# A change to a kernel

A Trainium2 kernel in Tile. Each change is traced through the code before it is run; then its result is given, and at the end why.

## The inputs

From the reference program:

~~~python
kernel_name = 'mk_gnn_preln_d1_gnn_r8_fca230'
_drawn_inputs = setup_inputs
def setup_inputs(seed: int=0):
    np.random.seed(seed)
    _w = jnp.asarray
    def _rec_inputs():
        import jax
        import jax.numpy as jnp
        _gk = jax.random.key(seed)
        x = -0.000202 + 1 * jax.random.normal(jax.random.fold_in(_gk, 1), (6250, 64), jnp.float32)
        _s = jax.random.randint(jax.random.fold_in(_gk, 2), (100000,), 0, 6250, jnp.int32)
        _d = jax.random.randint(jax.random.fold_in(_gk, 3), (100000,), 0, 6250, jnp.int32)
        _loop = jnp.arange(6250, dtype=jnp.int32)
        src = jnp.concatenate([_s, _d, _loop])
        dst = jnp.concatenate([_d, _s, _loop])
        _o = jnp.argsort(dst, stable=True)
        src = src[_o]
        dst = dst[_o]
        edge_attr_64 = -5.16925e-05 + 1.00005 * jax.random.normal(jax.random.fold_in(_gk, 11), (206250, 64), jnp.float32)
        return (x, src, dst, edge_attr_64)
    x, src, dst, edge_attr_64 = _rec_inputs()
    def _L0_gnn_setup():
        import jax, jax.numpy as jnp
        import numpy as np
        N_NODES = 12500
        N_EDGES = 200000
        D = 64
        key = jax.random.key(seed)
        ks = jax.random.split(key, 7)
        x = jax.random.normal(ks[0], (N_NODES, D), dtype=jnp.float32)
        edge_index = jax.random.randint(ks[1], (2, N_EDGES), 0, N_NODES, dtype=jnp.int64)
        edge_attr = jax.random.normal(ks[2], (N_EDGES, D), dtype=jnp.float32)
        s = 1.0 / np.sqrt(D)
        W1 = jax.random.normal(ks[3], (D, D), dtype=jnp.float32) * s
        b1 = jnp.zeros((D,), dtype=jnp.float32)
        W2 = jax.random.normal(ks[4], (D, D), dtype=jnp.float32) * s
        b2 = jnp.zeros((D,), dtype=jnp.float32)
        return {'x': x, 'edge_index': edge_index, 'edge_attr': edge_attr, 'W1': W1, 'b1': b1, 'W2': W2, 'b2': b2}
    _L0_gnn_all = _L0_gnn_setup()
    _L0_gnn_in = {k: v for k, v in _L0_gnn_all.items() if k in ('W1', 'b1', 'W2', 'b2')}
    del _L0_gnn_all
    return {'x': x, 'src': src, 'dst': dst, 'edge_attr_64': edge_attr_64, 'L0_gnn_W1': _L0_gnn_in['W1'], 'L0_gnn_b1': _L0_gnn_in['b1'], 'L0_gnn_W2': _L0_gnn_in['W2'], 'L0_gnn_b2': _L0_gnn_in['b2']}
def setup_inputs(seed=0):
    import zlib
    import numpy as np
    out = dict(_drawn_inputs(seed))
    spreads = {'L0_gnn_b1': (0.0, 0.8), 'L0_gnn_b2': (0.0, 0.8)}
    factors = {}
    for name, (base, spread) in spreads.items():
        noise = np.random.default_rng([zlib.crc32(name.encode()), seed]).standard_normal(out[name].shape)
        drawn = base * np.exp(spread * noise) if base else spread * noise
        out[name] = jnp.asarray(drawn.astype(out[name].dtype))
    for name, factor in factors.items():
        out[name] = (out[name] * factor).astype(out[name].dtype)
    return out
~~~

## The kernel

This version passes the check below.

~~~python
from contextlib import ExitStack
import concourse.bass as bass
import concourse.tile as tile
from concourse import mybir
from concourse.bass import ds
from concourse.masks import make_identity
from concourse._compat import with_exitstack
F32 = mybir.dt.float32
I32 = mybir.dt.int32
I16 = mybir.dt.int16
BF16 = mybir.dt.bfloat16
F16 = mybir.dt.float16
AF = mybir.ActivationFunctionType
ALU = mybir.AluOpType
AX = mybir.AxisListType
DVE = mybir.EngineType.DVE
N, E, D = 6250, 206250, 64
P = 128
G = 6
GE = P * G
NG = E // GE
TE = E - NG * GE
TP, TG = 71, 6
assert TP * TG == TE
TJ = 3
TD = TJ * P - (TE - P)
C = NG * G
CT = TJ + 1
CP = C + G
W = 32
WB = 512
R = 4
NB = N // (P * R)
TN = N - NB * P * R
EPS = 1e-5
LOOK = 12
AHEAD = 9
LAG = 2
AB = 4
RV = 16
H = 3
PP, RR = 112, 56
NP = PP * RR
assert (PP - 1) * RR < N <= NP
LASTR = N - (PP - 1) * RR
PARTS, BB = 28, 2
assert PARTS * BB == RR
S = 32
Q = PARTS * S // P
XC = 14
RAW = 5
F0 = RAW
KS = (NG + 1 - F0) // 2
assert F0 + 2 * KS == NG + 1
SETS = 3
assert KS % SETS == 0
NCH = KS // SETS
CC = SETS * 2 * H
ROUND = 1.5 * 2 ** 23
BIAS, STEP = 4096, 512
CHECKS = [NG // 4, NG // 2, 3 * NG // 4, NG - 6]
READY = [min(NG, -(-E * P * R * (c + 1) // (N * GE)) + 1) for c in range(NB)]
@with_exitstack
def kernel_body(
    ctx: ExitStack,
    tc: tile.TileContext,
    x: bass.AP,
    src_main: bass.AP,
    src_tail: bass.AP,
    dst_main: bass.AP,
    dst_tail: bass.AP,
    edge_attr: bass.AP,
    w1: bass.AP,
    b1: bass.AP,
    w2: bass.AP,
    b2: bass.AP,
    out: bass.AP,
):
    nc = tc.nc
    ctx.enter_context(tc.manual_schedule())
    const = ctx.enter_context(tc.tile_pool(name="const", bufs=1))
    edge = ctx.enter_context(tc.tile_pool(name="edge", bufs=LOOK))
    work = ctx.enter_context(tc.tile_pool(name="work", bufs=2))
    rank = ctx.enter_context(tc.tile_pool(name="rank", bufs=2))
    dram = ctx.enter_context(tc.tile_pool(name="dram", bufs=1, space=bass.MemoryType.DRAM))
    psum = ctx.enter_context(tc.tile_pool(name="psum", bufs=2, space=bass.MemoryType.PSUM))
    src_sb = const.tile([P, CP], I32, name="src_sb")
    dst_sb = const.tile([P, CP], I32, name="dst_sb")
    FIRST = (F0 + 2 * 2 * SETS) * G
    nc.sync.dma_start(out=src_sb[:, :FIRST], in_=src_main[:, :FIRST])
    ln_stack = ExitStack()
    lnp = ln_stack.enter_context(tc.tile_pool(name="ln", bufs=2))
    x_sb = lnp.tile([PP, RR, D], F32, name="x_sb", bufs=1)
    eps_sb = const.tile([P, 1], F32, name="eps_sb")
    nc.vector.memset(eps_sb, EPS)
    low = PP // 32 * 32
    nc.vector.memset(x_sb[low:PP, LASTR:].rearrange("p r d -> p (r d)"), 0.0)
    for r in range(0, RR, XC):
        nc.sync.dma_start(
            out=x_sb[:PP - 1, r:r + XC].rearrange("p r d -> p (r d)"),
            in_=x[:(PP - 1) * RR, :].rearrange("(p r) d -> p r d", r=RR)[:, r:r + XC].rearrange("p r d -> p (r d)"),
        )
        if r == 0:
            nc.sync.dma_start(out=x_sb[PP - 1:, :LASTR].rearrange("p r d -> p (r d)"),
                              in_=x[(PP - 1) * RR:, :].rearrange("(p r) d -> p (r d)", r=LASTR))
    nc.scalar.dma_start(out=src_sb[:, FIRST:C], in_=src_main[:, FIRST:])
    warm = const.tile([P, 1], F32, name="warm")
    nc.scalar.activation(warm, eps_sb, AF.Sqrt)
    def tail_load(t_sb, tail):
        flat = tail.rearrange("p j -> (p j)")
        nc.scalar.dma_start(out=t_sb[:, CP - CT:CP - 1], in_=flat[:TJ * P].rearrange("(p j) -> p j", j=TJ))
        nc.scalar.dma_start(out=t_sb[:, CP - 1:], in_=flat[TE - P:].rearrange("(p j) -> p j", j=1))
    nc.vector.memset(src_sb[:, C:CP - CT], 0.0)
    nc.vector.memset(dst_sb[:, C:CP - CT], 0.0)
    tail_load(src_sb, src_tail)
    nc.scalar.dma_start(out=dst_sb[:, :C], in_=dst_main)
    tail_load(dst_sb, dst_tail)
    w1_sb = const.tile([P, D], F32, name="w1_sb")
    w2_sb = const.tile([D, D], F32, name="w2_sb")
    b1_sb = const.tile([D, 1], F32, name="b1_sb")
    b2_sb = const.tile([P, D], F32, name="b2_sb")
    ident = lnp.tile([P, P], F32, name="ident", bufs=1)
    make_identity(nc, ident)
    slots = const.tile([P, WB], F32, name="slots")
    nc.gpsimd.iota(slots, pattern=[[1, WB]], base=1, channel_multiplier=0,
                   allow_small_or_imprecise_dtypes=True)
    ones = const.tile([P, P], F32, name="ones")
    nc.vector.memset(ones, 1.0)
    from0 = const.tile([P, S], F32, name="from0")
    nc.gpsimd.iota(from0, pattern=[[1, S]], base=0, channel_multiplier=0, allow_small_or_imprecise_dtypes=True)
    ident_b = const.tile([P, P], BF16, name="ident_b")
    nc.vector.tensor_copy(ident_b, ident)
    ones_b = const.tile([P, P], BF16, name="ones_b")
    nc.vector.memset(ones_b, 1.0)
    upper = const.tile([P, P], BF16, name="upper")
    nc.gpsimd.affine_select(out=upper, in_=ones_b, compare_op=ALU.is_gt, fill=0.0, base=0,
                            pattern=[[1, P]], channel_multiplier=-1)
    ids = const.tile([P, Q], F32, name="ids")
    for j in range(P // S):
        nc.gpsimd.iota(ids[j * S:(j + 1) * S], pattern=[[STEP * (P // S), Q]], base=BIAS + STEP * j,
                       channel_multiplier=1, allow_small_or_imprecise_dtypes=True)
    nodes_of = const.tile([P, BB], F32, name="nodes_of")
    nc.gpsimd.iota(nodes_of, pattern=[[PP, BB]], base=1, channel_multiplier=1, allow_small_or_imprecise_dtypes=True)
    hp = const.tile([PP, RR, 3, D], BF16, name="hp")
    h_rows = dram.tile([NP, D], F32, name="h_rows")
    z = const.tile([P, N + W], F32, name="z")
    nc.vector.memset(z[D:], 0.0)
    nc.vector.memset(z[:D, N:], 0.0)
    def attr_load(ea, g):
        if g < NG:
            nc.sync.dma_start(out=ea.rearrange("p j d -> p (j d)"),
                              in_=edge_attr[g * GE:(g + 1) * GE, :].rearrange("(p j) d -> p (j d)", j=G))
        else:
            nc.sync.dma_start(out=ea[:, G - CT:G - 1].rearrange("p j d -> p (j d)"),
                              in_=edge_attr[C * P:(C + TJ) * P, :].rearrange("(p j) d -> p (j d)", j=TJ))
            nc.sync.dma_start(out=ea[:, G - 1, :], in_=edge_attr[E - P:, :])
    def gather(xg, idx, n, rows):
        for j in range(n):
            nc.gpsimd.indirect_dma_start(
                out=xg[:, j, :], out_offset=None, in_=rows[:, :],
                in_offset=bass.IndirectOffsetOnAxis(ap=idx[:, j:j + 1], axis=0))
    def first_col(g):
        return 0 if g < NG else G - CT
    def pool_cols(g):
        return G - H if g >= F0 else G
    def load(g):
        ea = edge.tile([P, G, D], F32, name="ea")
        attr_load(ea, g)
        lo, hi = first_col(g), pool_cols(g)
        if g < RAW:
            xg = lnp.tile([P, G, D], F32, name="xr", bufs=RAW)
        else:
            xg = edge.tile([P, G - H, D], F32, name="xg")
        gather(xg[:, lo:], src_sb[:, g * G + lo:g * G + hi], hi - lo, x if g < RAW else h_rows)
        return ea, xg
    def cols_of(g):
        return slice(g * G + first_col(g), (g + 1) * G)
    loaded = [load(g) for g in range(RAW)]
    part = const.tile([P, NCH, CC], BF16, name="part")
    node = const.tile([P, NCH, CC], BF16, name="node")
    code = const.tile([P, NCH, CC], F32, name="code")
    of_part = const.tile([P, PARTS], F32, name="of_part")
    nc.vector.tensor_copy(of_part, from0[:, :PARTS])
    def of_sets(t_sb, c0, c1):
        g0, g1 = F0 + c0 * 2 * SETS, F0 + c1 * 2 * SETS
        return t_sb[:, g0 * G:g1 * G].rearrange("p (g j) -> p g j", j=G)[:, :, G - H:]
    def places(c0, c1):
        n = c1 - c0
        src = of_sets(src_sb, c0, c1)
        at = lambda t: t.rearrange("p c (g j) -> p (c g) j", j=H)
        row = lnp.tile([P, n, CC], F32, name="row", bufs=1)
        off = lnp.tile([P, n, CC], F32, name="off", bufs=1)
        second = lnp.tile([P, n, CC], F32, name="second", bufs=1)
        nc.vector.tensor_scalar(at(row), src, 1.0 / RR, 0.5 / RR - 0.5, op0=ALU.mult, op1=ALU.add)
        nc.vector.tensor_scalar(row, row, ROUND, ROUND - 1.0, op0=ALU.add, op1=ALU.subtract)
        nc.vector.scalar_tensor_tensor(at(off), at(row), float(-RR), src, op0=ALU.mult, op1=ALU.add)
        nc.vector.tensor_scalar(second, off, float(PARTS - RR), None, op0=ALU.is_ge)
        nc.vector.scalar_tensor_tensor(off, second, float(-PARTS), off, op0=ALU.mult, op1=ALU.add)
        nc.vector.scalar_tensor_tensor(node[:, c0:c1], second, float(PP), row, op0=ALU.mult, op1=ALU.add)
        nc.vector.tensor_scalar(part[:, c0:c1], off, float(RR), None, op0=ALU.add)
        nc.vector.tensor_scalar(code[:, c0:c1], off, float(STEP), float(BIAS + STEP * RR), op0=ALU.mult, op1=ALU.add)
    spot_rows = dram.tile([NCH * CC, P], BF16, name="spot_rows")
    ats, counts, marks, holds, ranks, spot_i = {}, {}, {}, {}, {}, {}
    def rank_at(c):
        ats[c] = rank.tile([P, CC, PARTS], BF16, name="at")
        nc.vector.tensor_tensor(ats[c], part[:, c].unsqueeze(2).to_broadcast([P, CC, PARTS]),
                                of_part.unsqueeze(1).to_broadcast([P, CC, PARTS]), ALU.is_equal)
    def rank_count(c):
        before = psum.tile([P, 2 * SETS, H, PARTS], F32, name="rows", bufs=2)
        at = ats[c].rearrange("p (g j) m -> p g j m", j=H)
        nc.tensor.matmul(before, upper, at, start=True, stop=False)
        for d in range(1, H):
            nc.tensor.matmul(before[:, :, d:], ones_b, at[:, :, :H - d], start=False, stop=(d == H - 1))
        counts[c] = before.rearrange("p g j m -> p (g j) m")
    def rank_of(c):
        mine = rank.tile([P, CC, PARTS], F16, name="mine", bufs=1)
        nc.vector.tensor_tensor(mine, counts.pop(c), ats[c], ALU.mult)
        ranks[c] = rank.tile([P, CC], F32, name="rank_of")
        nc.vector.tensor_reduce(ranks[c], mine, AX.X, ALU.add)
        spot_i[c] = rank.tile([P, CC], I16, name="spot_i")
        nc.vector.tensor_tensor(spot_i[c], ranks[c], code[:, c], ALU.add)
    def rank_marks(c):
        marks[c] = rank.tile([P, CC, PARTS], BF16, name="marks")
        nc.vector.tensor_tensor(marks[c], ats.pop(c), node[:, c].unsqueeze(2).to_broadcast([P, CC, PARTS]), ALU.mult)
    def rank_holds(c):
        holds[c] = rank.tile([P, CC, S], BF16, name="holds")
        nc.vector.tensor_tensor(holds[c], ranks[c].unsqueeze(2).to_broadcast([P, CC, S]),
                                from0.unsqueeze(1).to_broadcast([P, CC, S]), ALU.is_equal)
    def rank_fits(c):
        mine = of_sets(slot, c, c + 1)
        nc.vector.scalar_tensor_tensor(mine, ranks.pop(c).rearrange("p (g j) -> p g j", j=H), float(S), mine,
                                       op0=ALU.is_lt, op1=ALU.mult)
    def rank_turn(c):
        turned = psum.tile([CC, P], BF16, name="rows", bufs=2)
        nc.tensor.transpose(turned, spot_i.pop(c).bitcast(BF16), ident_b)
        sp = rank.tile([CC, P], BF16, name="sp")
        nc.scalar.copy(sp, turned)
        nc.sync.dma_start(out=spot_rows[c * CC:(c + 1) * CC, :], in_=sp)
    lines = {}
    def source(c):
        ps = psum.tile([PARTS, 2 * SETS, S], F32, name="rows", bufs=2)
        mk, oh = marks.pop(c), holds.pop(c)
        for i in range(2 * SETS):
            for t in range(H):
                nc.tensor.matmul(ps[:, i], mk[:, i * H + t, :], oh[:, i * H + t, :], start=(t == 0), stop=(t == H - 1))
        col = rank.tile([PARTS, 2 * SETS * S], I16, name="source")
        nc.scalar.copy(col, ps.rearrange("m i s -> m (i s)"))
        lines[c] = dram.tile([SETS, PARTS, 2 * S], I16, name="source_row", bufs=3)
        nc.sync.dma_start(out=lines[c].rearrange("k m s -> m k s"), in_=col.rearrange("m (k s) -> m k s", k=SETS))
    def ln_head(r):
        n = XC
        xv = x_sb[:, r:r + n]
        s = lnp.tile([PP, n], F32, name="ln_s")
        nc.vector.tensor_reduce(s, xv, AX.X, ALU.add)
        nc.vector.tensor_scalar_mul(s, s, 1.0 / D)
        nc.vector.tensor_tensor(xv, xv, s.unsqueeze(2).to_broadcast([PP, n, D]), ALU.subtract)
        sq = lnp.tile([PP, n, D], F32, name="ln_sq")
        nc.scalar.activation(sq, xv, AF.Square)
        return r, sq
    def ln_rows(r, sq):
        n = XC
        h = x_sb[:, r:r + n]
        v = lnp.tile([PP, n], F32, name="ln_v")
        nc.vector.tensor_reduce(v, sq, AX.X, ALU.add)
        nc.scalar.activation(v, v, AF.Sqrt, bias=eps_sb[:PP], scale=1.0 / D)
        nc.vector.reciprocal(v, v)
        nc.vector.scalar_tensor_tensor(h, h, 0.0, v.unsqueeze(2).to_broadcast([PP, n, D]),
                                       op0=ALU.max, op1=ALU.mult)
        nc.sync.dma_start(
            out=h_rows.rearrange("(p r) d -> p r d", r=RR)[:, r:r + n].rearrange("p r d -> p (r d)"),
            in_=h.rearrange("p r d -> p (r d)"),
        )
        return r, h
    def ln_turn(r, h):
        zv = z[:D, :NP].rearrange("d (p r) -> d p r", r=RR)
        for i in range(0, XC, 4):
            n = min(4, XC - i)
            pt = psum.tile([D, 4, PP], F32, name="rows", bufs=2)
            for u in range(n):
                nc.tensor.transpose(pt[:, u, :], h[:, i + u, :], ident[:PP, :PP])
            nc.scalar.copy(zv[:, :, r + i:r + i + n], pt[:, :n].rearrange("d u p -> d p u"))
    def ln_parts(r, h):
        hv = hp[:, r:r + XC]
        rest = lnp.tile([PP, XC, D], F32, name="rest")
        nc.scalar.copy(hv[:, :, 0], h)
        yield
        nc.vector.tensor_tensor(rest, h, hv[:, :, 0], ALU.subtract)
        nc.scalar.copy(hv[:, :, 1], rest)
        yield
        nc.vector.tensor_tensor(hv[:, :, 2], rest, hv[:, :, 1], ALU.subtract)
    def combine(xg, ea, n):
        nc.vector.tensor_tensor(xg[:, :n], xg[:, :n], ea[:, :n], ALU.add)
        msg = work.tile([P, G, D], F32, name="msg", bufs=3)
        nc.scalar.activation(msg[:, :n], xg[:, :n], AF.Relu)
        return msg
    left = const.tile([P, CP], I16, name="left")
    flag = const.tile([1, 1], I32, name="flag")
    most = const.tile([P, len(CHECKS)], F32, name="most")
    def find_left(i):
        lo = CHECKS[i - 1] * G if i else 0
        hi = CHECKS[i] * G if i + 1 < len(CHECKS) else CP
        lf, sl = left[:, lo:hi], slot[:, lo:hi]
        nc.vector.tensor_scalar(lf, sl, 1.0, None, op0=ALU.is_lt)
        nc.vector.scalar_tensor_tensor(lf, sl, float(W), lf, op0=ALU.is_gt, op1=ALU.add)
        nc.vector.scalar_tensor_tensor(lf, dst_sb[:, lo:hi], 1.0, lf, op0=ALU.add, op1=ALU.mult)
        if hi == CP:
            nc.vector.memset(left[:TD, CP - 1:], 0.0)
        nc.vector.tensor_reduce(most[:, i:i + 1], lf, AX.X, ALU.max)
        if hi < CP:
            return
        nc.vector.tensor_reduce(most[:, :1], most, AX.X, ALU.max)
        pf = psum.tile([P, R * D], F32, name="rows", bufs=2)
        nc.tensor.matmul(pf[0:1, 0:1], most[:, :1], ones[:, 0:1], start=True, stop=True)
        done = const.tile([1, NG + 1], F32, name="done")
        for c in range(-1, NB):
            to = READY[c + 1] + 1 if c + 1 < NB else NG + 1
            fr = READY[c] + 1 if c >= 0 else 0
            if fr < to:
                nc.vector.memset(done[:, fr:to], float(P * R * (c + 1)))
        nc.vector.tensor_tensor(done, base, done, ALU.is_lt)
        late = const.tile([1, 1], F32, name="late")
        nc.vector.tensor_reduce(late, done, AX.X, ALU.max)
        nc.vector.tensor_tensor(flag, late, pf[0:1, 0:1], ALU.add)
    starts = {}
    def window_start(g):
        if g % RV == 0:
            n = min(RV, NG + 1 - g)
            _, vals = nc.values_load_multi_w_load_instructions(
                dst_sb[0:1, g * G:(g + n - 1) * G + 1:G], engines=(DVE,), min_val=0, max_val=N - 1,
                skip_runtime_bounds_check_because="dst holds numbers of nodes")
            for k, v in enumerate(vals):
                starts[g + k] = v
        return starts.pop(g)
    backs, sources, spots, found, picked, halves, picks = {}, {}, {}, {}, {}, {}, {}
    def source_load(k):
        sources[k] = rank.tile([P, PARTS * 2 * S], I16, name="sources")
        nc.sync.dma_start(out=sources[k][:PP], in_=lines[k // SETS][k % SETS].rearrange("(o m) s -> o (m s)", o=1)
                          .to_broadcast([PP, PARTS * 2 * S]))
    def spot_load(k):
        spots[k] = rank.tile([P, 2 * H * P], BF16, name="spots")
        nc.sync.dma_start(out=spots[k], in_=spot_rows[k * 2 * H:(k + 1) * 2 * H, :]
                          .rearrange("(o t) s -> o (t s)", o=1).to_broadcast([P, 2 * H * P]))
    def find(k, b):
        if b == 0:
            found[k] = hot.tile([P, BB, PARTS, 2, S], BF16, name="found")
        nc.vector.tensor_scalar(found[k][:PP, b].rearrange("p m i s -> p (m i s)"), sources[k][:PP],
                                nodes_of[:PP, b:b + 1], None, op0=ALU.is_equal)
        if b == BB - 1:
            sources.pop(k)
    def back(k, q0, q1):
        if q0 == 0:
            backs[k] = hot.tile([P, Q, 2 * H, P], BF16, name="backs")
        for q in range(q0, q1):
            nc.vector.tensor_scalar(backs[k][:, q].rearrange("p t s -> p (t s)"), spots[k].bitcast(I16),
                                    ids[:, q:q + 1], None, op0=ALU.is_equal)
        if q1 == Q:
            spots.pop(k)
    J = P // S
    def slots_of(k, n0):
        ps = psum.tile([P, 2, 3 * D], F32, name="half", bufs=2)
        for u in range(2):
            i, q = divmod(n0 + u, Q)
            for b in range(BB):
                for j in range(J):
                    m = q * J + j
                    nc.tensor.matmul(ps[j * S:(j + 1) * S, u], found[k][:PP, b, m, i, :],
                                     hp[:, b * PARTS + m].rearrange("p t d -> p (t d)"),
                                     start=(b == 0), stop=(b == BB - 1))
        if n0 == 0:
            picked[k] = hot.tile([P, 2 * Q, 3 * D], BF16, name="picked")
        halves[k, n0] = ps
    def slots_out(k, n0):
        nc.scalar.copy(picked[k][:, n0:n0 + 2], halves.pop((k, n0)))
    def pick(g, cols):
        k, i = divmod(g - F0, 2)
        if cols[0] == 0:
            picks[g] = psum.tile([P, H, D], F32, name="pick", bufs=2)
        for u in cols:
            for q in range(Q):
                for t in range(3):
                    nc.tensor.matmul(picks[g][:, u], backs[k][:, q, i * H + u, :],
                                     picked[k][:, i * Q + q, t * D:(t + 1) * D],
                                     start=(q == 0 and t == 0), stop=(q == Q - 1 and t == 2))
    def norm_edges(xg):
        s = work.tile([P, G], F32, name="raw_s")
        nc.vector.tensor_reduce(s, xg, AX.X, ALU.add)
        nc.vector.tensor_scalar_mul(s, s, 1.0 / D)
        nc.vector.tensor_tensor(xg, xg, s.unsqueeze(2).to_broadcast([P, G, D]), ALU.subtract)
        sq = work.tile([P, G, D], F32, name="msg", bufs=3)
        nc.scalar.activation(sq, xg, AF.Square)
        fill()
        v = work.tile([P, G], F32, name="raw_v")
        nc.vector.tensor_reduce(v, sq, AX.X, ALU.add)
        nc.scalar.activation(v, v, AF.Sqrt, bias=eps_sb, scale=1.0 / D)
        fill()
        nc.vector.reciprocal(v, v)
        nc.vector.scalar_tensor_tensor(xg, xg, 0.0, v.unsqueeze(2).to_broadcast([P, G, D]),
                                       op0=ALU.max, op1=ALU.mult)
    aggs, hots, taken, msgs, banks = {}, {}, {}, {}, []
    def sum_into_z(g):
        at = window_start(g)
        nc.vector.tensor_tensor(z[:, ds(at, W)], z[:, ds(at, W)], aggs.pop(g), ALU.add)
    def one_hot(g):
        lo = first_col(g)
        n = G - lo
        oh = work.tile([P, G, W], F32, name="oh")
        nc.vector.tensor_tensor(
            oh[:, lo:], slot[:, cols_of(g)].unsqueeze(2).to_broadcast([P, n, W]),
            slots[:, :W].unsqueeze(1).to_broadcast([P, n, W]), ALU.is_equal)
        hots[g] = oh
    def enter(g):
        if g <= NG and g not in taken:
            taken[g] = loaded[g] if g < RAW else load(g)
    def messages(g):
        lo, m = first_col(g), pool_cols(g)
        ea, xg = taken.pop(g)
        if g < RAW:
            norm_edges(xg)
        nc.vector.tensor_tensor(ea[:, lo:m], ea[:, lo:m], xg[:, lo:m], ALU.add)
        if m < G:
            nc.vector.tensor_tensor(ea[:, m:], ea[:, m:], picks.pop(g), ALU.add)
        msg = work.tile([P, G, D], F32, name="msg", bufs=3)
        nc.scalar.activation(msg[:, lo:], ea[:, lo:], AF.Relu)
        msgs[g] = msg
    def window_sum(g):
        lo, oh, msg = first_col(g), hots.pop(g), msgs.pop(g)
        if g % AB == 0:
            banks.append(psum.tile([P, AB, W], F32, name="agg", bufs=2))
        pa = banks[-1][:, g % AB]
        for j in range(lo, G):
            i = (j - lo) % 2
            nc.tensor.matmul(pa[i * D:(i + 1) * D], msg[:, j, :], oh[:, j, :], start=(j < lo + 2), stop=(j >= G - 2))
        aggs[g] = pa
    xbs = {}
    def old_rows(c):
        n0 = c * P * R
        p, r = (P, R) if c < NB else (TN, 1)
        xb = work.tile([P, R, D], F32, name="xb")
        nc.sync.dma_start(out=xb[:p, :r].rearrange("p r d -> p (r d)"),
                          in_=x[n0:n0 + p * r, :].rearrange("(p r) d -> p (r d)", r=r))
        return xb
    def hidden(c):
        n0 = c * P * R
        p, r = (P, R) if c < NB else (TN, 1)
        p1 = psum.tile([D, P * R], F32, name="rows", bufs=2)
        nc.tensor.matmul(p1[:, :p * r], w1_sb, z[:, n0:n0 + p * r], start=True, stop=True)
        xb = xbs.pop(c) if c in xbs else old_rows(c)
        h1 = work.tile([D, R, P], F32, name="h1")
        nc.scalar.activation(h1[:, :r, :p], p1[:, :p * r].rearrange("d (p r) -> d r p", r=r), AF.Relu, bias=b1_sb)
        return h1, xb
    def result(c, h1, xb):
        n0 = c * P * R
        p, r = (P, R) if c < NB else (TN, 1)
        p2 = psum.tile([P, R * D], F32, name="rows", bufs=2)
        for k in range(r):
            nc.tensor.matmul(p2[:p, k * D:(k + 1) * D], h1[:, k, :p], w2_sb, start=True, stop=True)
        o = work.tile([P, R, D], F32, name="o")
        nc.scalar.copy(o[:p, :r].rearrange("p r d -> p (r d)"), p2[:p, :r * D])
        return o, xb
    def store(c, o, xb):
        n0 = c * P * R
        p, r = (P, R) if c < NB else (TN, 1)
        nc.vector.tensor_tensor(xb[:p, :r], xb[:p, :r], b2_sb[:p].unsqueeze(1).to_broadcast([p, r, D]), ALU.add)
        nc.vector.tensor_tensor(o[:p, :r], o[:p, :r], xb[:p, :r], ALU.add)
        nc.sync.dma_start(out=out[n0:n0 + p * r, :].rearrange("(p r) d -> p (r d)", r=r),
                          in_=o[:p, :r].rearrange("p r d -> p (r d)"))
    hid, res = {}, {}
    def blocks_behind(g):
        for c in sorted(res):
            store(c, *res.pop(c))
        for c in sorted(hid):
            res[c] = result(c, *hid.pop(c))
        for c in range(NB):
            if READY[c] == g:
                hid[c] = hidden(c)
    def chunk(i, then):
        if i % (2 * SETS) == 0 and 0 <= i // (2 * SETS) < NCH:
            then(i // (2 * SETS))
    def is_set(k):
        return 0 <= k < KS
    def half(g):
        k, i = divmod(g - F0, 2)
        first = ((0, 2), (8, 10))[i]
        later = ((4, 6), (12,))[i]
        now = is_set(k + 1)
        enter(g + AHEAD)
        if i == 0:
            if is_set(k + 3):
                source_load(k + 3)
        elif is_set(k + 3):
            spot_load(k + 3)
        if g >= 1:
            window_sum(g - 1)
        if now:
            for n0 in first:
                slots_of(k + 1, n0)
                slots_out(k + 1, n0)
        if g >= LAG:
            sum_into_z(g - LAG)
            blocks_behind(g - LAG)
        messages(g)
        if g < NG:
            pick(g + 1, (0, 1))
        if now:
            for n0 in later:
                slots_of(k + 1, n0)
                slots_out(k + 1, n0)
        if g < NG:
            pick(g + 1, (2,))
        one_hot(g)
        if i == 0:
            if is_set(k + 1):
                back(k + 1, 4, Q)
            if is_set(k + 2):
                find(k + 2, 0)
        else:
            if is_set(k + 2):
                back(k + 2, 0, 4)
                find(k + 2, 1)
        at = g - F0
        chunk(at + 14, rank_at)
        chunk(at + 13, rank_count)
        chunk(at + 12, rank_of)
        chunk(at + 11, rank_marks)
        chunk(at + 11, rank_turn)
        chunk(at + 10, rank_holds)
        chunk(at + 10, rank_fits)
        chunk(at + 9, source)
        if g in CHECKS:
            find_left(CHECKS.index(g))
    def fill():
        while split:
            if next(split[0], True) is None:
                return
            split.pop(0)
    slot = const.tile([P, CP], I16, name="slot")
    base = const.tile([1, NG + 1], F32, name="base")
    def slots_of_edges():
        nc.vector.tensor_copy(dst_sb[0:1, C:C + 1], dst_sb[0:1, CP - CT:CP - CT + 1])
        nc.vector.tensor_copy(base, dst_sb[0:1, 0:C + 1:G])
        pb = psum.tile([P, P * R], F32, name="rows", bufs=2)
        nc.tensor.matmul(pb[:, :NG + 1], ones[0:1, :], base, start=True, stop=True)
        nc.vector.scalar_tensor_tensor(
            slot[:, :C].rearrange("p (g j) -> p g j", j=G),
            dst_sb[:, :C].rearrange("p (g j) -> p g j", j=G), 1.0,
            pb[:, :NG].unsqueeze(2).to_broadcast([P, NG, G]), op0=ALU.add, op1=ALU.subtract)
        nc.vector.scalar_tensor_tensor(
            slot[:, CP - CT:], dst_sb[:, CP - CT:], 1.0,
            pb[:, NG:NG + 1].to_broadcast([P, CT]), op0=ALU.add, op1=ALU.subtract)
        nc.vector.memset(slot[:TD, CP - 1:], 0.0)
        nc.vector.memset(slot[:, C:CP - CT], 1.0)
    heads, rows = [], []
    places(0, 2)
    rank_at(0)
    rank_count(0)
    for r in range(0, RR, XC):
        heads.append(ln_head(r))
        if r == 0:
            rank_of(0)
            rank_marks(0)
            rank_holds(0)
        if len(heads) > 1:
            rows.append(ln_rows(*heads[-2]))
        if r == XC:
            rank_turn(0)
            source(0)
    rows.append(ln_rows(*heads[-1]))
    split = [ln_parts(*r) for r in rows]
    nc.sync.dma_start(out=w1_sb[:D], in_=w1)
    nc.sync.dma_start(out=w1_sb[D:], in_=w1)
    nc.sync.dma_start(out=w2_sb, in_=w2)
    nc.sync.dma_start(out=b1_sb, in_=b1.rearrange("(d o) -> d o", o=1))
    nc.sync.dma_start(out=b2_sb, in_=b2.rearrange("(o d) -> o d", o=1).to_broadcast([P, D]))
    slots_of_edges()
    for r in rows:
        ln_turn(*r)
    rank_fits(0)
    for g in range(AHEAD):
        enter(g)
    places(2, NCH)
    for k in (0, 1):
        source_load(k)
        spot_load(k)
    for g in range(RAW):
        enter(g + AHEAD)
        messages(g)
        one_hot(g)
        if g == 0:
            rank_at(1)
            rank_count(1)
        if g == 1:
            rank_of(1)
            rank_marks(1)
            rank_turn(1)
        if g == 2:
            rank_holds(1)
            rank_fits(1)
            source(1)
        if g == 3:
            rank_at(2)
            rank_count(2)
        if g >= 1:
            window_sum(g - 1)
        if g > LAG:
            sum_into_z(g - LAG - 1)
    sum_into_z(RAW - LAG - 1)
    while split:
        fill()
    ln_stack.close()
    hot = ctx.enter_context(tc.tile_pool(name="hot", bufs=2))
    find(0, 0)
    find(0, 1)
    back(0, 0, Q)
    for n0 in range(0, 2 * Q, 2):
        slots_of(0, n0)
        slots_out(0, n0)
    source_load(2)
    spot_load(2)
    pick(F0, (0, 1, 2))
    find(1, 0)
    find(1, 1)
    back(1, 0, 4)
    for g in range(F0, NG + 1):
        half(g)
    xbs[NB] = old_rows(NB)
    for c in sorted(hid):
        res[c] = result(c, *hid.pop(c))
    window_sum(NG)
    for c in sorted(res):
        store(c, *res.pop(c))
    for g in range(NG + 1 - LAG, NG + 1):
        sum_into_z(g)
    store(NB, *result(NB, *hidden(NB)))
    def all_windows(msg, lf, n):
        for w in range(0, N, WB):
            wn = min(WB, N - w)
            lw = work.tile([P, G], F32, name="lw")
            nc.vector.tensor_scalar(lw[:, :n], lf, float(w), None, op0=ALU.subtract)
            pw = psum.tile([D, WB], F32, name="rows", bufs=2)
            for j in range(n):
                ow = work.tile([P, WB], F32, name="ow")
                nc.vector.tensor_scalar(ow[:, :wn], slots[:, :wn], lw[:, j:j + 1], None, op0=ALU.is_equal)
                nc.tensor.matmul(pw[:, :wn], msg[:, j, :], ow[:, :wn], start=(j == 0), stop=(j == n - 1))
            nc.vector.tensor_tensor(z[:D, w:w + wn], z[:D, w:w + wn], pw[:, :wn], ALU.add)
    any_left = nc.values_load(flag[0:1, 0:1], min_val=0, max_val=P * N)
    with tc.If(any_left > 0):
        with tc.For_i(0, NG, 1) as i:
            idx = work.tile([P, G], I32, name="idx")
            lf = work.tile([P, G], F32, name="lf")
            nc.vector.tensor_copy(idx, src_sb[:, ds(i * G, G)])
            nc.vector.tensor_copy(lf, left[:, ds(i * G, G)])
            ea = edge.tile([P, G, D], F32, name="ea")
            nc.sync.dma_start(out=ea.rearrange("p j d -> p (j d)"),
                              in_=edge_attr[ds(i * GE, GE), :].rearrange("(p j) d -> p (j d)", j=G))
            xa = hot.tile([P, G, D], F32, name="xa")
            gather(xa, idx, G, h_rows)
            all_windows(combine(xa, ea, G), lf, G)
        ea = edge.tile([P, G, D], F32, name="ea")
        attr_load(ea, NG)
        xa = hot.tile([P, G, D], F32, name="xa")
        gather(xa[:, G - CT:], src_sb[:, CP - CT:], CT, h_rows)
        all_windows(combine(xa[:, G - CT:], ea[:, G - CT:], CT), left[:, CP - CT:], CT)
        for c in range(NB + 1):
            store(c, *result(c, *hidden(c)))
_OUTS = [((N, D), 'float32')]
def kernel(x, src, dst, edge_attr_64, L0_gnn_W1, L0_gnn_b1, L0_gnn_W2, L0_gnn_b2):
    import numpy as _np
    import concourse.bacc as _bacc
    import concourse.tile as _tile
    from concourse import mybir as _mybir
    from concourse.bass_utils import run_bass_kernel_spmd as _run
    def groups(a):
        a = _np.asarray(a)
        main = a[:NG * GE].reshape(NG, P, G).transpose(1, 0, 2).reshape(P, NG * G)
        return main, a[NG * GE:].reshape(TP, TG)
    src_main, src_tail = groups(src)
    dst_main, dst_tail = groups(dst)
    ins = {
        "x": x, "src_main": src_main, "src_tail": src_tail, "dst_main": dst_main, "dst_tail": dst_tail,
        "edge_attr": edge_attr_64, "w1": L0_gnn_W1, "b1": L0_gnn_b1, "w2": L0_gnn_W2, "b2": L0_gnn_b2,
    }
    nc = _bacc.Bacc("TRN2", target_bir_lowering=False, num_devices=1)
    arrays, args = {}, []
    for name, a in ins.items():
        a = _np.ascontiguousarray(a)
        arrays[f"in_{name}_dram"] = a
        args.append(nc.dram_tensor(f"in_{name}_dram", a.shape, _mybir.dt.from_np(a.dtype), kind="ExternalInput").ap())
    for i, (shape, dtype) in enumerate(_OUTS):
        dt = _mybir.dt.from_np(_np.dtype(dtype))
        args.append(nc.dram_tensor(f"out_{i}_dram", shape, dt, kind="ExternalOutput").ap())
    with _tile.TileContext(nc) as tc:
        kernel_body(tc, *args)
    r = _run(nc, [arrays], core_ids=[0])
    got = tuple(r.results[0][f"out_{i}_dram"] for i in range(len(_OUTS)))
    return got[0]
~~~

## The check

Each version is built for the chip and then run in the instruction-level simulator with its race detector on. The run must end, and the outputs must be finite and agree with the reference within bounds. A version can fail by a data race, a semaphore race, a deadlock, NaN or inf, wrong values, a read of memory that it has not written, or a refusal by the build. The simulator fills memory that was never written with NaN and refuses most reads of bytes that still belong to an earlier tile. Tile gives a tile its slot at its first write; tiles of one tag take their slots in the order in which the code first writes them, while other ready work may be reordered; a deadlock over slots is found when the kernel is built.

## Change 1, to the kernel above

~~~diff
--- before.py
+++ after.py
@@ -16,7 +16,7 @@
 DVE = mybir.EngineType.DVE
 N, E, D = 6250, 206250, 64
 P = 128
-G = 6
+G = 8
 GE = P * G
 NG = E // GE
 TE = E - NG * GE
@@ -27,16 +27,16 @@
 C = NG * G
 CT = TJ + 1
 CP = C + G
-W = 32
+W = 48
 WB = 512
 R = 4
 NB = N // (P * R)
 TN = N - NB * P * R
 EPS = 1e-5
-LOOK = 12
-AHEAD = 9
+LOOK = 9
+AHEAD = 6
 LAG = 2
-AB = 4
+AB = 8
 RV = 16
 H = 3
 PP, RR = 112, 56
@@ -48,7 +48,7 @@
 S = 32
 Q = PARTS * S // P
 XC = 14
-RAW = 5
+RAW = 4
 F0 = RAW
 KS = (NG + 1 - F0) // 2
 assert F0 + 2 * KS == NG + 1
@@ -373,14 +373,18 @@
         nc.scalar.copy(picked[k][:, n0:n0 + 2], halves.pop((k, n0)))
     def pick(g, cols):
         k, i = divmod(g - F0, 2)
-        if cols[0] == 0:
-            picks[g] = psum.tile([P, H, D], F32, name="pick", bufs=2)
+        ps, lo = picks[g][len(picks[g]) - 2 + (cols[0] > 0)]
         for u in cols:
             for q in range(Q):
-                for t in range(3):
-                    nc.tensor.matmul(picks[g][:, u], backs[k][:, q, i * H + u, :],
-                                     picked[k][:, i * Q + q, t * D:(t + 1) * D],
-                                     start=(q == 0 and t == 0), stop=(q == Q - 1 and t == 2))
+                nc.tensor.matmul(ps[:, u - lo, :3].rearrange("p t d -> p (t d)"), backs[k][:, q, i * H + u, :],
+                                 picked[k][:, i * Q + q], start=(q == 0), stop=(q == Q - 1))
+    def room(g):
+        ea, m = taken[g][0], G - H
+        picks[g] = []
+        for lo, n in ((0, 2), (2, 1)):
+            ps = psum.tile([P, 2, 4, D], F32, name="pick", bufs=3)
+            nc.scalar.copy(ps[:, :n, 3], ea[:, m + lo:m + lo + n])
+            picks[g].append((ps, lo))
     def norm_edges(xg):
         s = work.tile([P, G], F32, name="raw_s")
         nc.vector.tensor_reduce(s, xg, AX.X, ALU.add)
@@ -418,14 +422,15 @@
             norm_edges(xg)
         nc.vector.tensor_tensor(ea[:, lo:m], ea[:, lo:m], xg[:, lo:m], ALU.add)
         if m < G:
-            nc.vector.tensor_tensor(ea[:, m:], ea[:, m:], picks.pop(g), ALU.add)
+            for (ps, lo), n in zip(picks.pop(g), (2, 1)):
+                nc.vector.tensor_reduce(ea[:, m + lo:m + lo + n], ps[:, :n].rearrange("p j t d -> p j d t"), AX.X, ALU.add)
         msg = work.tile([P, G, D], F32, name="msg", bufs=3)
         nc.scalar.activation(msg[:, lo:], ea[:, lo:], AF.Relu)
         msgs[g] = msg
     def window_sum(g):
         lo, oh, msg = first_col(g), hots.pop(g), msgs.pop(g)
         if g % AB == 0:
-            banks.append(psum.tile([P, AB, W], F32, name="agg", bufs=2))
+            banks.append(psum.tile([P, AB, W], F32, name="agg", bufs=1))
         pa = banks[-1][:, g % AB]
         for j in range(lo, G):
             i = (j - lo) % 2
@@ -500,6 +505,7 @@
             blocks_behind(g - LAG)
         messages(g)
         if g < NG:
+            room(g + 1)
             pick(g + 1, (0, 1))
         if now:
             for n0 in later:
@@ -616,7 +622,9 @@
         slots_out(0, n0)
     source_load(2)
     spot_load(2)
-    pick(F0, (0, 1, 2))
+    room(F0)
+    pick(F0, (0, 1))
+    pick(F0, (2,))
     find(1, 0)
     find(1, 1)
     back(1, 0, 4)
~~~

### Trace

1. The hunks in order.
- `G = 8`: changes GE, NG, TE, C, CP, KS, NCH and READY, and every `[P, G, ...]` tile.
- `W = 48`: changes `z`, `oh`, `agg` and the window test. `LOOK = 9` and `AHEAD = 6` change the `edge` slots. `AB = 8` changes the `agg` shape.
- `RAW = 4`: changes F0, the `xr` bufs and the prologue loop.
- `pick`: one matmul per q of 192 columns into `ps[:, u - lo, :3]`.
- New `room`: two PSUM tiles `[P, 2, 4, D]`, tag "pick", bufs=3, and a ScalarE copy of `ea` into part 3.
- `messages`: `tensor_reduce` over t replaces the add.
- `agg` goes to bufs=1.
- `room(g + 1)` in `half`; `room(F0)` and two picks in the prologue.

2. Constants. GE = 1024 and NG = 201, since 201·1024 = 205824. TE = 426 = 71·6, so the assert holds. TD = 384 − 298 = 86. KS = (202 − 4)//2 = 99 and 4 + 198 = 202. 99 % 3 = 0, so NCH = 33. C = 1608, CP = 1616, FIRST = 16·8 = 128. `of_sets(.., 0, 2)` reads groups 4..15, columns below 128, which is the first DMA. The last set ends at group 202, column 1616 = CP. All three asserts hold.

3. PSUM banks. "rows" takes 2 banks and "half" (1536 B) takes 2. "pick" is 2·4·64·4 = 2048 B, one bank times 3. "agg" is 8·48·4 = 1536 B, one bank. The total is 2 + 2 + 3 + 1 = 8, which fits exactly.

4. Slots of "pick". Call the tiles A(g) for lo=0 and B(g) for lo=2. `room(4)` first writes A(4) and B(4). In `half(4)`, `messages(4)` reads both before `room(5)` writes A(5) and B(5). A(5) takes the third slot, and B(5) needs a slot freed by a reduce that is earlier in program order. Those reduces depend on `pick(4, ..)`, also earlier. Trip g=100 has the same shape, and `half(201)` calls no `room`. No cycle forms.

5. Slot of "agg" with one buffer. Can the new tile wait on a reader issued later? In `half(9)`, `window_sum(8)` makes a new tile and comes before `sum_into_z(7)`, the last reader of the old tile. The matmul is on PE and the sum is on DVE.
- DVE instructions before `sum_into_z(7)` all come from `half(8)` or earlier.
- Between the two calls stand only `slots_of` (PE) and `slots_out` (ACT).
- `sum_into_z(7)` needs `window_sum(7)`, issued in `half(8)`, and `window_start`, a DVE load.

So the PE stalls and then proceeds, and no engine queue holds a cycle. Whether the builder under `manual_schedule` accepts a release that is traced after the first write is not shown by the printed lines; this stays open. New tiles occur at g = 0, 8, …, 200, and groups 200 and 201 share the last one.

6. The seed in PSUM. `nc.scalar.copy(ps[:, :n, 3], ...)` writes fp32 to columns 192..255 and, for A, 448..511. The matmuls for u=0 write columns 0..191, and those for u=1 write 256..447. Does `start=(q == 0)` destroy the seed or the earlier sum? The Trainium skill, "PSUM — Partial Sum Buffer", states that the first matmul clears the written-bits of the bank and leaves the data. The u=0 group finishes q=0..6 before u=1 starts, matmuls complete in program order, and no matmul addresses part 3. Seed and sums both survive. Copy, matmuls and reduce are accesses to one Tile tile, ordered by its same-bank tracking.

7. Indices in `pick`. `len(picks[g]) - 2 + (cols[0] > 0)` gives 0 for (0, 1) and 1 for (2,). For B, `u - lo` = 0. The moving operand `picked[k][:, i * Q + q]` is 192 bf16 columns, within 512. The reduce reads `ps[:, :n]`: for B only j=0, whose parts 0..2 come from matmuls and part 3 from the copy. The sum hi + mid + lo + ea equals the old result. The reduce has one PSUM input on DVE, which is legal. In `messages` the name `lo` is reused: `for (ps, lo), n in zip(picks.pop(g), (2, 1))`.

8. Following that reuse. A `for` target stays bound in the function, so after the loop `lo` = 2. The next lines are `msg = work.tile(...)` and `nc.scalar.activation(msg[:, lo:], ea[:, lo:], AF.Relu)`. For g ≥ F0, `m = 5 < 8`, so the loop runs and only `msg[:, 2:]` is written. For g = 0..3, `m = G`, the loop is skipped and `lo` stays 0.

`window_sum(g)` computes its own `lo = first_col(g)` = 0 for g < NG and runs `for j in range(lo, G)` with `msg[:, j, :]` as a matmul operand. For g=4, called in `half(5)`, j=0 and j=1 read `msg` columns that this tile never wrote. The tag "msg" has bufs=3 and has already held the `sq` and `msg` tiles of groups 0..3, eight tiles. The bytes therefore belong to an earlier tile, and the simulator refuses that read. This holds on every schedule and for every g from 4 to 200.

For g=201, `first_col` = 4, but the activation reads `ea[:, 2:]`. `attr_load` writes only columns 4..7 of that tile, so columns 2 and 3 are a second stale read, met much later.

9. Tail group in `room(201)`. It reads `ea[:, 5:7]` and `ea[:, 7:8]`, both written by `attr_load` (`G - CT:G - 1` and `G - 1`). `taken[g + 1]` exists, because `enter(g + AHEAD)` runs six groups ahead.

10. Edge slots. The start loads `ea` for groups 0..5, then `enter(g + 6)` precedes `messages(g)`, so 7 tiles are live against LOOK = 9. This closes with two to spare.

11. SBUF. `ea` goes from 12·1536 = 18432 B to 9·2048 = 18432 B. `xg` goes from 12·768 = 9216 B to 9·1280 = 11520 B. `oh` grows from 1536 to 3072 B, `msg` from 4608 to 6144 B, and `xa` from 3072 to 4096 B. `part`, `node` and `code` shrink from 44 chunks to 33 (6336 B to 4752 B). Net growth is about 5 KiB. The rank prologue has no changed step except F0; `half(4)` runs `rank_of(2)` at at+12 = 12, after `rank_count(2)` at g=3.

12. Window width. 1024 edges at 33 per node span about 31 nodes, within W = 48, and the `left` path covers any excess.

13. Weighing. Two build risks remain possible: the single "agg" slot and the SBUF growth. Neither is shown to fail. The read of `msg[:, 0:2]` in `window_sum(4)` is certain once the kernel runs, and it precedes any output value. The forecast is a refused read of bytes that still hold an earlier tile's data.

Verdict before the run: it reads memory that it has not written, or goes out of bounds (chance of passing: 2 in 100).

### Result

The version read memory that it had not written, or went out of bounds.

~~~text
RuntimeError: Attempt to read data for sbuf tensor msg_1026 (id: 129) accessed memory that's potentially conflicting with
  - msg_711 (line 393, id: 112)
~~~

## Trying a fix

Step 8 found this fault. `msg_1026` is the `msg` tile whose columns 0 and 1 stay unwritten; `msg_711`, at line 393, counts out to the `sq` tile of `norm_edges`, same tag. The loop target needs its own name; `room` and `pick` reuse `lo` harmlessly.

~~~diff
--- before.py
+++ after.py
@@ -423,6 +423,6 @@
         nc.vector.tensor_tensor(ea[:, lo:m], ea[:, lo:m], xg[:, lo:m], ALU.add)
         if m < G:
-            for (ps, lo), n in zip(picks.pop(g), (2, 1)):
-                nc.vector.tensor_reduce(ea[:, m + lo:m + lo + n], ps[:, :n].rearrange("p j t d -> p j d t"), AX.X, ALU.add)
+            for (ps, first), n in zip(picks.pop(g), (2, 1)):
+                nc.vector.tensor_reduce(ea[:, m + first:m + first + n], ps[:, :n].rearrange("p j t d -> p j d t"), AX.X, ALU.add)
         msg = work.tile([P, G, D], F32, name="msg", bufs=3)
         nc.scalar.activation(msg[:, lo:], ea[:, lo:], AF.Relu)
~~~

With `lo` left at `first_col(g)`, the activation writes `msg[:, 0:]` for groups 4 to 200 and `msg[:, 4:]` for group 201, exactly the columns that `window_sum` reads. No tile or bank count changes, and the build already accepted both. What remains untested is later: the ScalarE seed surviving `start` in the "pick" bank, the single "agg" slot at run time, and the tail group. The arithmetic favours all three. Chance of passing: 87 in 100.

The patched version passed the check.

The pass confirms the cause: giving the target its own name lets the activation cover every column that `window_sum` reads, and the matching second read for group 201 goes with it. The patch cures the fault, adds no order and gives up no part of the change. The run also bears out the forecast's open points, the seed, the single "agg" slot and the tail group, in the simulator; the patched version was not run on a chip.

## Why change 1 failed

By Python's scoping, a rule of the code, a `for` target stays bound in its function after the loop ends. In the kernel before the change no loop in `messages` rebound `lo`, so the activation wrote every column that `window_sum` reads. A chip would be harmed too: stale bytes would be summed into `z` in place of two of the eight message columns of each group from 4 to 200.

The trace in hindsight. The forecast before the run was right, and step 8 decided it. Step 1 is false in two names: `G = 8` changes neither TE nor C, because 268·768 = 201·1024 = 205824 leaves TE at 426, and 268·6 = 201·8 = 1608. In step 11 the listed items sum to 2304 + 1536 + 1536 + 1024 − 1584 = 4816 B, with both buffers of `xa` counted. The step does not list `base` and `done`, `[1, NG + 1]` tiles that shrink by 268 B each, so the net is between 4 and 4.5 KiB and "about 5 KiB" is high. Nor does it list `xr`, 5·1536 = 7680 B to 4·2048 = 8192 B, whose pool is closed before `hot` opens. Step 5 left the single "agg" slot open, and step 13 weighed it beside the SBUF growth; the patched version keeps both and passed, so neither was a fault.

To carry over. When a change adds a `for` loop inside a function, check that its targets do not rebind a name whose earlier value a later line still needs, here as a slice bound, and compare the range a tile is written over with the range its readers use.
